# A change to a kernel

A Trainium2 kernel in raw Bass for eight cores. Each change is traced through the code before it is run; then its result is given, and at the end why.

## The inputs

From the reference program:

~~~python
kernel_name = 'mk_seq_postln_d1_jaxref_2048_860b9f'
def setup_inputs(seed: int = 0):
    np.random.seed(seed)
    _w = jnp.asarray
    def _L0_attn_setup():
        import jax, jax.numpy as jnp
        import numpy as np
        D_INNER = 2048
        D_STATE = 16
        DT_RANK = 128
        BATCH = 2
        SEQLEN = 2048
        key = jax.random.key(seed)
        ks = jax.random.split(key, 5)
        x = jax.random.normal(ks[0], (BATCH, SEQLEN, D_INNER), dtype=jnp.float32)
        x_proj_w = jax.random.normal(ks[1], (DT_RANK + 2 * D_STATE, D_INNER), dtype=jnp.float32) * (1.0 / np.sqrt(D_INNER))
        dt_proj_w = jax.random.normal(ks[2], (D_INNER, DT_RANK), dtype=jnp.float32) * (1.0 / np.sqrt(DT_RANK))
        dt_proj_b = jax.random.normal(ks[3], (D_INNER,), dtype=jnp.float32) * 0.1
        a_init = jnp.broadcast_to(jnp.arange(1, D_STATE + 1, dtype=jnp.float32)[None, :], (D_INNER, D_STATE))
        A_log = jnp.log(a_init)
        D_param = jnp.ones((D_INNER,), dtype=jnp.float32)
        return {'x': x, 'x_proj_w': x_proj_w, 'dt_proj_w': dt_proj_w, 'dt_proj_b': dt_proj_b, 'A_log': A_log, 'D_param': D_param}
    _L0_attn_in = _L0_attn_setup()
    def _L0_ffn_setup():
        import jax, jax.numpy as jnp
        import numpy as np
        EPS = 1e-07
        CURVATURE = 1.0
        MAX_NORM_RATIO = 0.99
        B, L, N, K = (4, 2048, 2048, 2048)
        def _ternary_init(key, n, k):
            rand = jax.random.normal(key, (n, k), dtype=jnp.float32)
            threshold = 0.5 * jnp.mean(jnp.abs(rand))
            return jnp.where(rand > threshold, 1.0, jnp.where(rand < -threshold, -1.0, 0.0)).astype(jnp.float32)
        key = jax.random.key(seed)
        kx, kw = jax.random.split(key)
        x = jax.random.normal(kx, (B, L, N), dtype=jnp.float32)
        weight = _ternary_init(kw, N, K)
        scale = jnp.full((K,), 1.0 / np.sqrt(N), dtype=jnp.float32)
        return {'x': x, 'weight': weight, 'scale': scale}
    _L0_ffn_in = _L0_ffn_setup()
    _d = {
        "L0_attn_x": _L0_attn_in["x"],
        "L0_attn_x_proj_w": _L0_attn_in["x_proj_w"],
        "L0_attn_dt_proj_w": _L0_attn_in["dt_proj_w"],
        "L0_attn_dt_proj_b": _L0_attn_in["dt_proj_b"],
        "L0_attn_A_log": _L0_attn_in["A_log"],
        "L0_attn_D_param": _L0_attn_in["D_param"],
        "L0_ffn_weight": _L0_ffn_in["weight"],
        "L0_ffn_scale": _L0_ffn_in["scale"],
    }
    _x0 = _d["L0_attn_x"]
    _d["L0_attn_x"] = jax.random.normal(jax.random.fold_in(jax.random.key(seed), 1), (8, 2048, 2048), dtype=_x0.dtype)
    del _x0
    return _d
~~~

## The kernel

This version passes the check below. Parts that the changes do not touch are left out, as marked.

~~~python
import numpy as np
import ml_dtypes
import concourse.bass as bass
import concourse.mybir as mybir
from concourse.bass_utils import run_bass_kernel_spmd
from contextlib import ExitStack
F32 = mybir.dt.float32
BF16 = mybir.dt.bfloat16
AF = mybir.ActivationFunctionType
ALU = mybir.AluOpType
L = 2048
DM = 2048
NST = 16
TL = 512
NCH = L // TL
NDT = DM // 128
NKT = 16
NTB = TL // 128
NP = NST // 2
STEPS = NDT * NP
NK = NCH * STEPS
NJ = NCH * NDT
END = NK + STEPS
EPS_LN = 1e-5
EPS_F = 1e-7
MAXN = 0.99
RD = 1.0 / DM
SEMS = (
# ... lines 29 to 35 left out
    "a_exp", "d1_add", "d0", "a0", "carry", "zero_col", "bc_ev", "du_ev", "sp_exp", "sp_ln", "dae", "st_ev",
    "r_ev", "mhi_ev", "mean_ev", "mrow_ev", "chi_ev", "cw_ev", "e_ev", "srr", "see", "see_v",
    "arow", "fe", "sq", "lnq", "rq",
    "nmr", "o_ev", "o_ev_v",
    "a_neg", "diag_d", "diag_h", "diag", "diag_c", "scan", "row", "row_t", "r2", "r2_t",
    "cmul", "u_h", "u",
)
TP = (1, 3, 5)
GP = (0, 2, 4, 6, 7)
NTP = len(TP)
LAST = NCH - 1
S_MEAN = 10
S_MROW = 18
S_FFN = 13
S_RT = 13
S_SRR = ((48, 52, 56, 60), (52, 54, 56, 60))
S_VAR = 62
S_SEE = ((71, 74, 77, 80), (74, 76, 78, 80))
S_V2 = (82, 83)
S_R2 = ((89, 98, 107, 116), (90, 91, 92, 93))
FFN_STEP = 5
S_BC = 90
S_DU = 106
S_XQ = (20, 30, 44, 74)
S_CAST = 4
S_SUM = 14
SUM_GAP = 7
NH = 2
LAG = 7
NR = 26
NG = 5
ROWS = ("m2", "srd", "var", "ve", "epse", "v2r", "v2", "num", "a", "w1", "d",
        "f1", "o", "om", "f2", "ff")
PER_TB = ("nm0", "nm", "mm", "bq")
PER_TB_LAST = ("nm", "mm", "bq")
AROWS = ("lnve", "rs2", "lv", "v", "w", "ld", "rd", "lo", "ro")
def n_row(c, name, tb=None):
    per = PER_TB if c < LAST else PER_TB_LAST
    base = c * (len(ROWS) + NTB * len(PER_TB)) if c < LAST else 0
    if tb is None:
        return base + ROWS.index(name) + 1
    return base + len(ROWS) + tb * len(per) + per.index(name) + 1
def n_arow(c, name):
    return c * len(AROWS) + AROWS.index(name) + 1
def n_a2(c, tb):
    return c * NTB + tb + 1
def r2_step(c, tb):
    return S_R2[c == LAST][tb]
def r2_at(k, after):
    for c in range(NCH):
        for tb in range(NTB):
            if (c + 1) * STEPS + r2_step(c, tb) + after == k:
                return c, tb
    return None
def ffn_at(st):
    n = st - S_FFN
    return min(max(2 * n, 0, 4 + FFN_STEP * (n - 2)), NKT * (NDT + 1))
def kt_done(kt):
    return next(st for st in range(STEPS) if ffn_at(st) >= 17 * (kt + 1))
def tile_u(j):
    return ("u_h", j + 1) if j < 2 else ("u", j - 1)
def gth(k):
    j, p = divmod(k, NP)
    return j * len(GP) + GP.index(p) + 1
class K:
    def build(s):
# ... lines 102 to 115 left out
        s.wbf_d = dr("wbf", [NKT, 128, NDT, 128], BF16, kind="Internal").ap()
        s.bcscr_d = dr("bcscr", [NP, 2 * TL], BF16, kind="Internal").ap()
        with ExitStack() as ctx:
            def sb(name, shape, dt):
                return ctx.enter_context(nc.sbuf_tensor(name, shape, dt))
            s.c_xpw = sb("c_xpw", [128, NDT, 160], BF16)
            s.c_dtw = sb("c_dtw", [128, DM], BF16)
# ... lines 123 to 127 left out
            s.c_scl = sb("c_scl", [128, NKT], F32)
            s.eye_b = sb("eye_b", [128, 128], BF16)
            s.avg_b = sb("avg_b", [128, 128], BF16)
            s.sel_b = sb("sel_b", [128, 1], BF16)
            s.cw_scl = sb("cw_scl", [128, 1], F32)
            s.state = sb("state", [128, NDT, NST], BF16)
            s.cw = sb("cw", [128, NKT, 128], BF16)
            s.mean_b = sb("mean_b", [128, TL], BF16)
# ... lines 136 to 139 left out
            s.x_b = sb("x_b", [128, 24, TL], BF16)
# ... lines 141 to 144 left out
            s.u_b = sb("u_b", [128, 2, TL], BF16)
# ... lines 146 to 153 left out
            s.r_b = sb("r_b", [128, NR, TL], BF16)
            s.rT = sb("rT", [128, NTB, DM], BF16)
            s.w_sl = sb("w_sl", [128, 2, NDT, 128], BF16)
            s.e_k = sb("e_k", [128, 2, TL], BF16)
            s.eT = sb("eT", [128, NTB, DM], BF16)
            s.r2_b = sb("r2_b", [128, DM], F32)
# ... lines 160 to 165 left out
            pa = ctx.enter_context(nc.psum_tensor("pa", [128, 2048], F32))
            pb = ctx.enter_context(nc.psum_tensor("pb", [128, 2048], F32))
# ... lines 168 to 172 left out
            s.sem = {nm: ctx.enter_context(nc.semaphore(nm)) for nm in SEMS}
# ... lines 174 to 178 left out
            block.vector(s.vector_program)
        return nc
    def x_slot(s, j):
        return s.x_b[:, j % 24, :]
    def r2(s, c, tb):
        return s.r2_late[tb] if c == LAST else s.r2_b[:]
    def t(s, name):
        names = ("mean", "srr", "see", "r2sum", "r2sq", "lnq", "rq", "nmr",
                 "nm", "mm", "bq", "m2", "var", "ve", "epse", "lnve", "rs2",
                 "v2r", "v2", "lv", "v", "w", "num", "a", "d", "ld", "rd",
                 "f1", "o", "om", "lo", "ro", "f2", "ff", "srd", "w1",
                 "nm0")
        return s.tok[:, names.index(name), :]
    def sync_program(s, e):
        S = s.sem
# ... lines 194 to 199 left out
        s.sync_ut(e, 1)
        for p in GP:
            s.sync_crep(e, 0, p)
        for k in range(END):
            c, st = divmod(k, STEPS)
            j, p = divmod(k, NP)
            if c > 0 and st in (2, 3):
                s.load_w(e, c * NKT + st - 2)
            for kt in range(2, NKT):
                if c > 0 and st == kt_done(kt - 2):
                    s.load_w(e, c * NKT + kt)
            if k < NK and p - 1 in TP:
                s.sync_ht(e, j, TP.index(p - 1))
            if p == 3 and 2 <= j + 1 < NJ:
                s.sync_ut(e, j + 1)
            if st == S_BC + 6 and c + 1 < NCH:
                s.sync_bc(e, c + 1)
            if c + 1 < NCH and st - (STEPS - 1) in GP:
                s.sync_crep(e, c + 1, st - (STEPS - 1))
            if 1 <= c < NCH and st + 1 in GP:
                s.sync_crep(e, c, st + 1)
            for g in range(NKT):
                if k == S_SUM - 4 + SUM_GAP * g:
                    s.load_w(e, g)
            if c > 0:
                s.sync_tokens(e, c - 1, st)
            if r2_at(k, 6):
                s.sync_out(e, *r2_at(k, 6))
        e.wait_ge(S["out_st"], NCH * NTB * 16)
    def sync_tokens(s, e, c, st):
        S = s.sem
        i, off = divmod(st - S_RT, 2)
        if off == 0 and 0 <= i < NDT:
            s.sync_rt(e, c, i)
        for kt in range(NKT):
            if st == kt_done(kt):
                n = c * NKT + kt
                e.wait_ge(S["e_ev"], n + 1)
                if kt == 0 and c > 0:
                    e.wait_ge(S["sq"], c * NTB)
                e.dma_start_transpose(
                    out=s.eT[:, :, kt * 128:(kt + 1) * 128],
                    in_=s.e_k[:, n % 2, :]
                ).then_inc(S["et1" if n % 2 else "et0"], 16)
    def sync_out(s, e, c, tb):
        S = s.sem
        row = c * TL + tb * 128
        if c == LAST and tb >= 2:
            e.wait_ge(S["o_ev_v"], tb - 1)
        else:
            e.wait_ge(S["o_ev"], c * NTB + tb + 1)
        e.dma_start(out=s.out_d[row:row + 128, :], in_=s.r2(c, tb)
                    ).then_inc(S["out_st"], 16)
    def sync_ht(s, e, j, w):
        S = s.sem
        k = j * NP + TP[w]
        e.wait_ge(S["scan"], k + 1)
        if j > 0:
            e.wait_ge(S["yt_mm"], (j - 1) * NTP + w + 1)
        e.dma_start_transpose(
            out=s.hT[:, w, :, :],
            in_=s.h[:, TP[w], :, :].rearrange("p n t -> p (n t)")
        ).then_inc(S["ht%d" % w], 16)
    def sync_bc(s, e, c):
        S = s.sem
# ... lines 265 to 276 left out
    def sync_crep(s, e, c, p):
        S = s.sem
        if p == 0:
            e.wait_ge(S["bc_scr"], (c + 1) * 16)
        if c > 0:
            e.wait_ge(S["cmul"], gth(c * STEPS - NP + p))
        e.dma_start(
            out=s.C_rep[:, GP.index(p), :, :].rearrange("q n t -> q (n t)"),
            in_=s.bcscr_d[p:p + 1, :].broadcast_to([128, 2 * TL])
        ).then_inc(S["crep%d" % p], 16)
    def sync_ut(s, e, j):
        S = s.sem
        e.wait_ge(S[tile_u(j)[0]], tile_u(j)[1])
        if j >= 3:
            e.wait_ge(S["b_mm"], (j - 2) * NP)
        e.dma_start_transpose(out=s.uT[:, j % 3, :, :],
                              in_=s.u_b[:, j % 2, :]
                              ).then_inc(S["ut%d" % (j % 3)], 16)
    def sync_rt(s, e, c, i):
        S = s.sem
        e.wait_ge(S["r_ev"], c * NDT + i + 1)
        if i == 0 and c > 0:
            e.wait_ge(S["r2"], c * NTB)
        e.dma_start_transpose(
            out=s.rT[:, :, i * 128:(i + 1) * 128],
            in_=s.r_b[:, (c * NDT + i) % NR, :]).then_inc(S["rt_in"], 16)
    def load_w(s, e, g):
        S = s.sem
        if g < NKT:
            e.wait_ge(S["wc%d" % (g % 2)], (g // 2 + 1) * 16)
        if g >= 2:
            e.wait_ge(S["ffn_mm"], g - 1)
        e.dma_start(out=s.w_sl[:, g % 2, :, :], in_=s.wbf_d[g % NKT]
                    ).then_inc(S["w1" if g % 2 else "w0"], 16)
    def gpsimd_program(s, e):
        S = s.sem
        e.dma_start(out=s.c_xpw[:], in_=s.xpw_d).then_inc(S["xpw_in"], 16)
        for q in range(4):
            s.gpsimd_x(e, 0, q)
        e.dma_start(out=s.c_dtw[:], in_=s.dtw_d).then_inc(S["dtw_in"], 16)
        for p in range(NH, NP):
            s.diag_b(e, 0, p, S["diag"])
        for w in range(NTP):
            s.diag_c(e, 0, w)
        for k in range(NK + S_FFN):
            c, st = divmod(k, STEPS)
            j, p = divmod(k, NP)
            if 0 < k <= NK and (k - 1) % NP in GP:
                s.gpsimd_cmul(e, k - 1)
            if p == 4 and j + 2 < NJ:
                s.tile_u(e, j + 2, S["u"])
            if p == 6 and NDT <= j + 2 < NJ:
                s.gpsimd_carry(e, j + 2)
            for g in range(NKT):
                if k == S_CAST + SUM_GAP * g:
                    if g >= 2:
                        e.wait_ge(S["wc%d" % (g % 2)], g // 2 * 16)
                    e.dma_start(out=s.wbf_d[g], in_=s.wsw_d[g]
                                ).then_inc(S["wc%d" % (g % 2)], 16)
            for q in range(4):
                if c + 1 < NCH and st == S_XQ[q]:
                    s.gpsimd_x(e, c + 1, q)
            if c + 1 < NCH and st >= STEPS - NP:
                s.diag_b(e, c + 1, st - (STEPS - NP), S["diag"])
            if 1 <= c < NCH and st + 1 in TP:
                s.diag_c(e, c, TP.index(st + 1))
            if 1 <= c <= LAST:
                s.token_values(e, c - 1, st, S["row"])
            hit = r2_at(k, 1)
            if hit and hit[0] < LAST:
                s.gpsimd_r2(e, *hit)
    def gpsimd_x(s, e, c, q):
        S = s.sem
        if c * 4 + q >= 6:
            e.wait_ge(S["d_mm"], (c * 4 + q - 6) * 4 + 4)
        j = c * NDT + q * 4
        xin = s.xT_d.rearrange("(dt p) l -> p dt l", p=128)[
            :, q * 4:q * 4 + 4, c * TL:(c + 1) * TL]
        e.dma_start(out=s.x_b[:, j % 24:j % 24 + 4, :], in_=xin
                    ).then_inc(S["xq%d" % q], 16)
    def tile_u(s, e, j, done):
        S = s.sem
        c, dt = divmod(j, NDT)
        e.wait_ge(S["sp_ln"], j + 1)
        if dt % 4 == 0:
            e.wait_ge(S["xq%d" % (dt // 4)], (c + 1) * 16)
        if j >= 2:
            e.wait_ge(S["ut%d" % ((j - 2) % 3)], ((j - 2) // 3 + 1) * 16)
        e.tensor_tensor(s.u_b[:, j % 2, :], s.delta[:, j % 3, :],
                        s.x_slot(j), ALU.mult).then_inc(done, 1)
    def gpsimd_carry(s, e, j):
        S = s.sem
        e.wait_ge(S["a0"], j - NDT + 1)
        e.wait_ge(S["st_ev"], (j - NDT) * 2 + 2)
        if j - NDT >= 3:
            e.wait_ge(S["b_mm"], (j - 2) * NP)
        e.tensor_tensor(
            s.carry[:, j % 3, :], s.a0_f[:],
            s.state[:, j % NDT, :].rearrange("p (q n) -> p q n", n=2)[
                :, :, 1], ALU.mult).then_inc(S["carry"], 1)
    def gpsimd_cmul(s, e, k):
        S = s.sem
        c, st = divmod(k, STEPS)
        p = k % NP
        g = gth(k) - 1
        if st < NP:
            e.wait_ge(S["crep%d" % p], (c + 1) * 16)
        e.wait_ge(S["scan"], k + 1)
        if g >= NG:
            e.wait_ge(S["y_mm"], g - NG + 1)
        e.tensor_tensor(s.g[:, g % NG, :, :], s.h[:, p, :, :],
                        s.C_rep[:, GP.index(p), :, :], ALU.mult
                        ).then_inc(S["cmul"], 1)
    def diag_b(s, e, c, p, done):
        S = s.sem
        e.wait_ge(S["bct_in"], (c + 1) * 16)
        if c > 0:
            e.wait_ge(S["b_mm"], c * STEPS - NP + p + 1)
        e.tensor_tensor(
            s.diagB[:, p, :, :, :],
            s.eye_b[:].unsqueeze(1).unsqueeze(2).broadcast_to(
                [128, NTB, 2, 128]),
            s.bcT[:, :, 2 * p:2 * p + 2].unsqueeze(3).broadcast_to(
                [128, NTB, 2, 128]), ALU.mult).then_inc(done, 1)
    def diag_c(s, e, c, w):
        S = s.sem
        n = NST + 2 * TP[w]
        if c > 0:
            e.wait_ge(S["yt_mm"], (c * NDT - 1) * NTP + w + 1)
        e.tensor_tensor(
            s.diagC[:, w, :, :, :],
            s.eye_b[:].unsqueeze(1).unsqueeze(2).broadcast_to(
                [128, NTB, 2, 128]),
            s.bcT[:, :, n:n + 2].unsqueeze(3).broadcast_to(
                [128, NTB, 2, 128]), ALU.mult).then_inc(S["diag_c"], 1)
    def token_values(s, e, c, st, row):
        S = s.sem
        t = s.t
        tt, ts = e.tensor_tensor, e.tensor_scalar
        def after(name):
            e.wait_ge(row, n_row(c, name))
# ... lines 418 to 447 left out
        if st == S_V2[c == LAST] + 4:
            e.wait_ge(S["arow"], n_arow(c, "rd"))
            tt(t("f1"), t("num"), t("rd"), ALU.mult).then_inc(row, 1)
            after("f1")
            tt(t("o"), t("f1"), t("v"), ALU.mult).then_inc(row, 1)
            after("o")
            ts(t("om"), t("o"), EPS_F, None, ALU.max).then_inc(row, 1)
        if st == S_V2[c == LAST] + 6:
            e.wait_ge(S["arow"], n_arow(c, "ro"))
            ts(t("f2"), t("ro"), MAXN, 1.0, ALU.mult, ALU.min
               ).then_inc(row, 1)
            after("f2")
            tt(t("ff"), t("f1"), t("f2"), ALU.mult).then_inc(row, 1)
    def token_mean(s, e, c, tb, row):
        t = s.t
        tt = e.tensor_tensor
        col = slice(tb, tb + 1)
        e.wait_ge(row, n_row(c, "nm", tb))
        tt(t("mm")[:, col], t("nm")[:, col], t("nm")[:, col], ALU.mult
           ).then_inc(row, 1)
        e.wait_ge(row, n_row(c, "mm", tb))
        tt(t("bq")[:, col], t("epse")[:, col], t("mm")[:, col],
           ALU.subtract).then_inc(row, 1)
    def gpsimd_r2(s, e, c, tb):
        S = s.sem
        t = s.t
        row = S["row"]
        col = slice(tb, tb + 1)
        n = c * NTB + tb
        e.wait_ge(S["fe"], n + 1)
        if n > 0:
            e.wait_ge(S["out_st"], n * 16)
        e.tensor_tensor(s.r2_b[:], s.eT[:, tb, :], s.rT[:, tb, :], ALU.add
                        ).then_inc(S["r2"], 1)
        e.tensor_scalar(t("nm0")[:, col], t("r2sum")[:, col], -RD, None,
                        ALU.mult).then_inc(row, 1)
        e.wait_ge(row, n_row(c, "nm0", tb))
        e.tensor_tensor(t("nm")[:, col], t("nm0")[:, col],
                        t("mean")[:, col], ALU.subtract).then_inc(row, 1)
        s.token_mean(e, c, tb, row)
    def vector_r2(s, e, tb):
        S = s.sem
        t = s.t
        row = S["row_t"]
        col = slice(tb, tb + 1)
        if tb == 0:
            e.wait_ge(row, n_row(LAST, "ff"))
            e.wait_ge(S["out_st"], LAST * NTB * 16)
        e.scalar_tensor_tensor(
            s.r2(LAST, tb), s.eT[:, tb, :], t("ff")[:, col], s.rT[:, tb, :],
            ALU.mult, ALU.add, accum_out=t("r2sum")[:, col]
        ).then_inc(S["r2_t"], 1)
        e.wait_ge(S["r2_t"], tb + 1)
        e.tensor_scalar(t("nm")[:, col], t("r2sum")[:, col], -RD, None,
                        ALU.mult).then_inc(row, 1)
        s.token_mean(e, LAST, tb, row)
    def tensor_program(s, e):
        S = s.sem
# ... lines 506 to 513 left out
        s.dpre_mm(e, 0, s.ps_f(1))
        e.wait_ge(S["bc_ev"], 1)
        s.dpre_mm(e, 1, s.ps_m)
        e.wait_ge(S["const_in"], 80)
        e.wait_ge(S["memsets"], 8)
        e.wait_ge(S["diag_d"], NDT)
        for k in range(-1, END):
            c, st = divmod(k, STEPS)
            j, p = divmod(k, NP)
            if p == 0 and 2 <= j + 2 < NJ:
                s.tensor_dpre(e, j + 2)
            if 0 <= k + 1 < NK:
                s.tensor_b(e, k + 1)
# ... lines 527 to 529 left out
                s.tensor_y(e, k - LAG)
            if (k - LAG) % NP in TP:
                s.tensor_yt(e, k - LAG)
            if k >= 0:
                s.tensor_misc(e, k, c, st)
                s.tensor_ffn(e, k, c, st)
    def bc_mm(s, e, c, dt):
        e.matmul(s.ps_bc, s.c_xpw[:, dt, 128:160], s.x_slot(c * NDT + dt),
                 start=(dt == 0), stop=(dt == NDT - 1)
                 ).then_inc(s.sem["bc_mm"], 1)
    def du_mm(s, e, c, dt, out):
        e.matmul(out, s.c_xpw[:, dt, 0:128], s.x_slot(c * NDT + dt),
                 start=(dt == 0), stop=(dt == NDT - 1)
                 ).then_inc(s.sem["du_mm"], 1)
    def dpre_mm(s, e, j, out):
        dt = j % NDT
        e.matmul(out, s.c_dtw[:, dt * 128:(dt + 1) * 128], s.du_b[:],
                 start=True, stop=True).then_inc(s.sem["dpre_mm"], 1)
    def tensor_dpre(s, e, j):
        S = s.sem
        c, dt = divmod(j - 2, NDT)
        e.wait_ge(S["sp_exp"], j)
        if dt == 2 and c > 0:
            e.wait_ge(S["mean_ev"], c)
        if dt == 3 and c > 0:
            e.wait_ge(S["mrow_ev"], c)
# ... lines 556 to 560 left out
    def tensor_y(s, e, k):
        S = s.sem
# ... lines 563 to 565 left out
        if p == 0 and j > 0:
            e.wait_ge(S["r_ev"], j)
        g = gth(k) - 1
        e.wait_ge(S["cmul"], g + 1)
# ... lines 570 to 576 left out
    def tensor_yt(s, e, k):
        S = s.sem
# ... lines 579 to 585 left out
        for tb in range(NTB):
            for n in range(2):
                mm = e.matmul(s.ps_y[:, tb * 128:(tb + 1) * 128],
                              s.hT[:, w, n * NTB + tb, :],
                              s.diagC[:, w, tb, n, :], start=False,
                              stop=False, skip_group_check=True)
        mm.then_inc(S["yt_mm"], 1)
    def tensor_b(s, e, k):
        S = s.sem
        c = k // STEPS
        j, p = divmod(k, NP)
        if p == 0:
            e.wait_ge(S["ut%d" % (j % 3)], (j // 3 + 1) * 16)
        if j % NDT == 0:
            if c == 0 and p < NH:
# ... lines 601 to 605 left out
        for tb in range(NTB):
# ... lines 607 to 611 left out
            if tb == 0 and c > 0:
                if p == 0:
                    e.wait_ge(S["carry"], j - NDT + 1)
                e.matmul(s.ps_b[:, k % 2, 1, 0:1], s.eye_b[:],
                         s.carry[:, j % 3, p:p + 1], start=False, stop=True,
                         skip_group_check=True)
        mm.then_inc(S["b_mm"], 1)
    def tensor_misc(s, e, k, c, st):
        S = s.sem
        if 1 <= c <= NCH and S_MEAN <= st < S_MEAN + 4:
            if st == S_MEAN:
                e.wait_ge(S["sp_exp"], min(k // NP + 3, NJ))
            for dt in range((st - S_MEAN) * 4, (st - S_MEAN) * 4 + 4):
                j = (c - 1) * NDT + dt
                e.wait_ge(S["r_ev"], j + 1)
                e.matmul(s.ps_m, s.avg_b[:], s.r_b[:, j % NR, :],
                         start=(dt == 0), stop=(dt == NDT - 1)
                         ).then_inc(S["mean_mm"], 1)
        if 1 <= c <= NCH and st == S_MROW:
            e.wait_ge(S["mean_ev"], c)
            e.wait_ge(S["sp_exp"], min(k // NP + 3, NJ))
            for tb in range(NTB):
                e.matmul(s.ps_m[:, tb:tb + 1],
                         s.mean_b[:, tb * 128:(tb + 1) * 128],
                         s.sel_b[:, 0:1], start=True, stop=True,
                         skip_group_check=True).then_inc(S["mrow_mm"], 1)
        if c + 1 < NCH and S_BC <= st < S_BC + 4:
            if st == S_BC:
                e.wait_ge(S["sp_exp"], k // NP + 3)
                for q in range(4):
                    e.wait_ge(S["xq%d" % q], (c + 2) * 16)
            for dt in range((st - S_BC) * 4, (st - S_BC) * 4 + 4):
                s.bc_mm(e, c + 1, dt)
        if c + 1 < NCH and S_DU <= st < S_DU + 4:
            if st == S_DU:
                e.wait_ge(S["sp_exp"], k // NP + 3)
            for dt in range((st - S_DU) * 4, (st - S_DU) * 4 + 4):
                s.du_mm(e, c + 1, dt, s.ps_m)
    def tensor_ffn(s, e, k, c, st):
        S = s.sem
        if c == 0 and st >= S_SUM and (st - S_SUM) % SUM_GAP == 0:
            g = (st - S_SUM) // SUM_GAP
            if g < NKT:
                if g >= 2:
                    e.wait_ge(S["cw_ev"], g - 1)
                e.wait_ge(S["w1" if g % 2 else "w0"], (g // 2 + 1) * 16)
                for dt in range(NDT):
                    mm = e.matmul(s.ps_f(g)[:, 0:128], s.avg_b[:],
                                  s.w_sl[:, g % 2, dt, :], start=(dt == 0),
                                  stop=(dt == NDT - 1))
                    if dt == NDT - 1:
                        mm.then_inc(S["ffn_mm"], 1)
        if not (1 <= c <= NCH and st >= S_FFN):
            return
        for m in range(ffn_at(st), ffn_at(st + 1)):
            kt, i = divmod(m, NDT + 1)
            g = c * NKT + kt
            if i == 0:
                if g - 2 >= NKT:
                    e.wait_ge(S["e_ev"], g - 2 - NKT + 1)
                else:
                    e.wait_ge(S["cw_ev"], NKT)
                e.wait_ge(S["w1" if g % 2 else "w0"], (g // 2 + 1) * 16)
            if i < NDT:
                e.matmul(s.ps_f(g), s.w_sl[:, g % 2, i, :],
                         s.r_b[:, ((c - 1) * NDT + i) % NR, :],
                         start=(i == 0), stop=False)
                continue
            if kt == 0:
                e.wait_ge(S["mean_ev"], c)
            e.matmul(s.ps_f(g), s.cw[:, kt, :], s.mean_b[:], start=False,
                     stop=True).then_inc(S["ffn_mm"], 1)
    def scalar_program(s, e):
        S = s.sem
        act = e.activation
        e.wait_ge(S["const_in"], 80)
        act(s.c_A[:], s.c_A[:], AF.Exp).then_inc(S["a_exp"], 1)
        act(s.c_D1[:], s.c_dp[:], AF.Identity, bias=1.0
            ).then_inc(S["d1_add"], 1)
        s.scalar_bc(e, 0)
        e.wait_ge(S["du_mm"], NDT)
        act(s.du_b[:], s.ps_f(0), AF.Copy).then_inc(S["du_ev"], 1)
        s.scalar_sp_exp(e, 0, s.ps_f(1))
        s.scalar_sp_ln(e, 0)
        s.scalar_sp_exp(e, 1, s.ps_m)
        s.scalar_sp_ln(e, 1)
        e.wait_ge(S["a_neg"], 1)
        e.wait_ge(S["memsets"], 8)
        s.scalar_dae(e, 0)
        s.scalar_dae(e, 1)
        for k in range(END):
            c, st = divmod(k, STEPS)
            j, p = divmod(k, NP)
            if k + 2 < NK:
                s.scalar_dae(e, k + 2)
            if p == 1 and j + 2 < NJ:
                s.scalar_sp_exp(e, j + 2, s.ps_m)
            if p == 2 and j + 2 < NJ:
                s.scalar_sp_ln(e, j + 2)
            if p == 3 and NDT <= j + 2 < NJ:
                s.scalar_first(e, j + 2)
            if p == 1 and 1 <= j <= NJ - NDT:
                s.scalar_state(e, j - 1, 1)
            if p == 5 and j < NJ - NDT:
                s.scalar_state(e, j, 0)
            if p == LAG and 1 <= j <= NJ:
                s.scalar_r(e, j - 1)
            if st == S_BC + 4 and c + 1 < NCH:
                s.scalar_bc(e, c + 1)
            if st == S_DU + 4 and c + 1 < NCH:
                e.wait_ge(S["du_mm"], (c + 2) * NDT)
                e.wait_ge(S["dpre_mm"], (c + 1) * NDT)
                act(s.du_b[:], s.ps_m, AF.Copy).then_inc(S["du_ev"], 1)
            if c == 0 and st >= S_SUM + 2 and (st - S_SUM - 2) % SUM_GAP == 0:
                g = (st - S_SUM - 2) // SUM_GAP
                if g < NKT:
                    e.wait_ge(S["ffn_mm"], g + 1)
                    act(s.cw[:, g, :], s.ps_f(g)[:, 0:128], AF.Copy,
                        scale=s.cw_scl[:, 0:1]).then_inc(S["chi_ev"], 1)
            if c > 0:
                s.scalar_tokens(e, c - 1, st)
            s.scalar_r2(e, k)
    def scalar_bc(s, e, c):
        S = s.sem
        e.wait_ge(S["bc_mm"], (c + 1) * NDT)
        if c > 0:
            e.wait_ge(S["bct_in"], c * 16)
            e.wait_ge(S["bc_scr"], c * 16)
        e.activation(s.bc32[:], s.ps_bc, AF.Copy).then_inc(S["bc_ev"], 1)
    def scalar_sp_exp(s, e, j, src):
        S = s.sem
        e.wait_ge(S["dpre_mm"], j + 1)
        if j >= 3:
            e.wait_ge(S[tile_u(j - 3)[0]], tile_u(j - 3)[1])
            e.wait_ge(S["dae"], (j - 2) * NP)
        dt = j % NDT
        e.activation(s.delta[:, j % 3, :], src, AF.Exp, bias=s.c_dtb[:, dt:dt + 1]
                     ).then_inc(S["sp_exp"], 1)
    def scalar_sp_ln(s, e, j):
        S = s.sem
        e.wait_ge(S["sp_exp"], j + 1)
        e.activation(s.delta[:, j % 3, :], s.delta[:, j % 3, :], AF.Ln, bias=1.0
                     ).then_inc(S["sp_ln"], 1)
    def scalar_dae(s, e, k):
        S = s.sem
# ... lines 757 to 767 left out
    def scalar_first(s, e, j):
        S = s.sem
# ... lines 770 to 782 left out
    def scalar_state(s, e, j, half):
        S = s.sem
        e.wait_ge(S["scan"], j * NP + 4 * half + 4)
        q = 4 * half
        e.activation(
            s.state[:, j % NDT, 2 * q:2 * q + 8],
            s.h[:, q:q + 4, :, TL - 1:TL].rearrange("p q n t -> p (q n t)"),
            AF.Copy).then_inc(S["st_ev"], 1)
    def scalar_r(s, e, j):
        S = s.sem
        e.wait_ge(S["d_mm"], j + 1)
        if j >= NR:
            old = (j - NR) // NDT
            e.wait_ge(S["ffn_mm"], (old + 2) * NKT)
            e.wait_ge(S["rt_in"], (old + 1) * NDT * 16)
        e.activation(s.r_b[:, j % NR, :], s.ps_y, AF.Copy
                     ).then_inc(S["r_ev"], 1)
    def scalar_tokens(s, e, c, st):
        S = s.sem
        act = e.activation
        t = s.t
        def after(name):
            e.wait_ge(S["arow"], n_arow(c, name))
        def after_row(name, tb=None):
            e.wait_ge(S["row" if c < LAST else "row_t"], n_row(c, name, tb))
        if st == S_MEAN + 4:
            e.wait_ge(S["mean_mm"], (c + 1) * NDT)
            e.wait_ge(S["ffn_mm"], (c + 1) * NKT)
            act(s.mean_b[:], s.ps_m, AF.Copy).then_inc(S["mhi_ev"], 1)
        if st == S_MROW + 1:
            e.wait_ge(S["mrow_mm"], (c + 1) * NTB)
            if c > 0:
                e.wait_ge(S["row"], n_row(c - 1, "var"))
            act(t("mean"), s.ps_m[:, 0:NTB], AF.Copy
                ).then_inc(S["mrow_ev"], 1)
        for kt in range(NKT):
            if st == kt_done(kt):
                n = c * NKT + kt
                e.wait_ge(S["ffn_mm"], n + NKT + 1)
                if n >= 2:
                    e.wait_ge(S["et1" if n % 2 else "et0"], n // 2 * 16)
                act(s.e_k[:, n % 2, :], s.ps_f(n), AF.Copy,
                    scale=s.c_scl[:, kt:kt + 1]).then_inc(S["e_ev"], 1)
        for tb in range(NTB):
            col = slice(tb, tb + 1)
            n = c * NTB + tb
            if st == S_SRR[c == LAST][tb]:
                if tb == 0:
                    e.wait_ge(S["rt_in"], (c + 1) * NDT * 16)
                    if c > 0:
                        e.wait_ge(S["out_st"], c * NTB * 16)
# ... lines 834 to 836 left out
                act(s.r2_b[:], s.rT[:, tb, :], AF.Square,
                    accum_out=t("srr")[:, col]).then_inc(S["srr"], 1)
            if st == S_SEE[c == LAST][tb] and not (c == LAST and tb >= 2):
                if tb == 0:
                    e.wait_ge(S["et0"], (c + 1) * NKT // 2 * 16)
                    e.wait_ge(S["et1"], (c + 1) * NKT // 2 * 16)
                    e.wait_ge(S["srr"], (c + 1) * NTB)
                else:
                    e.wait_ge(S["see"], n)
                act(s.r2_b[:], s.eT[:, tb, :], AF.Square,
                    accum_out=t("see")[:, col]).then_inc(S["see"], 1)
        if st == S_VAR + 1:
            after_row("ve")
# ... lines 850 to 865 left out
        if st == S_V2[c == LAST] + 5:
            after_row("om")
            act(t("lo"), t("om"), AF.Ln).then_inc(S["arow"], 1)
            after("lo")
            act(t("ro"), t("lo"), AF.Exp, scale=-1.0).then_inc(S["arow"], 1)
    def scalar_r2(s, e, k):
        S = s.sem
        act = e.activation
        t = s.t
        def after_row(c, name, tb=None):
            e.wait_ge(S["row" if c < LAST else "row_t"], n_row(c, name, tb))
        hit = r2_at(k, 0)
        if hit and hit[0] < LAST:
            c, tb = hit
            after_row(c, "ff")
            act(s.eT[:, tb, :], s.eT[:, tb, :], AF.Copy,
                scale=t("ff")[:, tb:tb + 1],
                accum_out=t("r2sum")[:, tb:tb + 1]).then_inc(S["fe"], 1)
        if r2_at(k, 3):
            s.scalar_r2sq(e, *r2_at(k, 3))
        if r2_at(k, 4):
            c, tb = r2_at(k, 4)
            col = slice(tb, tb + 1)
            n = n_a2(c, tb)
            after_row(c, "bq", tb)
            e.wait_ge(S["sq"], n)
            act(t("lnq")[:, col], t("r2sq")[:, col], AF.Ln, scale=RD,
                bias=t("bq")[:, col]).then_inc(S["lnq"], 1)
            e.wait_ge(S["lnq"], n)
            act(t("rq")[:, col], t("lnq")[:, col], AF.Exp, scale=-0.5
                ).then_inc(S["rq"], 1)
            e.wait_ge(S["rq"], n)
            act(t("nmr")[:, col], t("nm")[:, col], AF.Copy,
                scale=t("rq")[:, col]).then_inc(S["nmr"], 1)
        hit = r2_at(k, 5)
        if hit and not (hit[0] == LAST and hit[1] >= 2):
            c, tb = hit
            col = slice(tb, tb + 1)
            e.wait_ge(S["nmr"], n_a2(c, tb))
            act(s.r2(c, tb), s.r2(c, tb), AF.Identity,
                scale=t("rq")[:, col], bias=t("nmr")[:, col]
                ).then_inc(S["o_ev"], 1)
    def scalar_r2sq(s, e, c, tb):
        S = s.sem
        if c < LAST:
            e.wait_ge(S["r2"], c * NTB + tb + 1)
        else:
            e.wait_ge(S["r2_t"], tb + 1)
        e.activation(s.eT[:, tb, :], s.r2(c, tb), AF.Square,
                     accum_out=s.t("r2sq")[:, tb:tb + 1]
                     ).then_inc(S["sq"], 1)
    def vector_program(s, e):
        S = s.sem
        e.memset(s.dae_x[:, :, 1, 0:1], 0.0).then_inc(S["zero_col"], 1)
        e.memset(s.avg_b[:], RD).then_inc(S["memsets"], 1)
        e.memset(s.sel_b[:], 0.0).then_inc(S["memsets"], 1)
        e.memset(s.cw_scl[:], 0.0).then_inc(S["memsets"], 1)
        e.wait_ge(S["memsets"], 3)
        for q in (0, 32):
            e.memset(s.sel_b[q:q + 1, :], 1.0).then_inc(S["memsets"], 1)
        for q in (0, 32, 64):
            e.memset(s.cw_scl[q:q + 1, :], -float(DM)
# ... lines 928 to 941 left out
        for k in range(END):
# ... lines 943 to 953 left out
            if c > 0 and st == S_MEAN + 5:
                e.wait_ge(S["mhi_ev"], c)
                e.tensor_tensor(s.mean_b[32:33, :], s.ps_m[32:33, :],
                                s.mean_b[32:33, :], ALU.subtract
                                ).then_inc(S["mean_ev"], 1)
            if c == NCH:
                s.vector_last(e, st)
    def vector_last(s, e, st):
        S = s.sem
        t = s.t
        for tb in (2, 3):
            if st == S_SEE[1][tb]:
                if tb == 2:
                    e.wait_ge(S["et0"], NCH * NKT // 2 * 16)
                    e.wait_ge(S["et1"], NCH * NKT // 2 * 16)
                else:
                    e.wait_ge(S["see_v"], 1)
                e.scalar_tensor_tensor(
                    s.junk_late, s.eT[:, tb, :], 1.0, s.eT[:, tb, :],
                    ALU.mult, ALU.mult, accum_out=t("see")[:, tb:tb + 1]
                ).then_inc(S["see_v"], 1)
        s.token_values(e, LAST, st, S["row_t"])
        hit = r2_at(NK + st, 2)
        if hit and hit[0] == LAST:
            s.vector_r2(e, hit[1])
        for tb in (2, 3):
            if st == r2_step(LAST, tb) + 5:
                col = slice(tb, tb + 1)
                e.wait_ge(S["nmr"], n_a2(LAST, tb))
                e.tensor_scalar(s.r2(LAST, tb), s.r2(LAST, tb),
                                t("rq")[:, col], t("nmr")[:, col],
                                ALU.mult, ALU.add).then_inc(S["o_ev_v"], 1)
    def vector_scan(s, e, k):
        S = s.sem
        c = k // STEPS
        j, p = divmod(k, NP)
        if p % 4 == 0 and j > 0:
            e.wait_ge(S["st_ev"], min(j - 1, NJ - NDT - 1) * 2 + p // 4 + 1)
        if k >= NP and p in TP:
            e.wait_ge(S["ht%d" % TP.index(p)], j * 16)
# ... lines 994 to 1006 left out
_NC = None
def kernel(L0_attn_x, L0_attn_x_proj_w, L0_attn_dt_proj_w, L0_attn_dt_proj_b,
# ... lines 1009 to 1029 left out
    if _NC is None:
        _NC = K().build()
# ... lines 1032 to 1043 left out
~~~

## The check

Each version is built for the chip and then run in the instruction-level simulator with its race detector on. The run must end, and the outputs must be finite and agree with the reference within bounds. A version can fail by a data race, a semaphore race, a deadlock, NaN or inf, wrong values, a read of memory that it has not written, or a refusal by the build. The simulator fills memory that was never written with NaN and refuses most reads of bytes that still belong to an earlier tile. The race detector takes semaphore waits and drains, with what follows from them, as order. Queue order serves between TensorE's matmuls and transposes, except in the row-tile case below; on another engine it does not order a compute instruction's write after an earlier compute instruction's read, whatever the distance. It also counts as data races, when nothing orders them, two engines on one PSUM bank and 32-partition quadrant, reads included; two matmuls from different row tiles of one tiling mode into one bank and quadrant; and two Pool instructions in which different Q7 cores both read or both write the same 16 partitions, the cores being counted from each operand's start partition. A wait on an engine's compute instruction covers its earlier compute instructions. Most reads of SBUF or PSUM bytes last written under another tensor's name are refused, padding included.

## Change 1, to the kernel above

~~~diff
--- before.py
+++ after.py
@@ -39,6 +39,7 @@
     "nmr", "o_ev", "o_ev_v",
     "a_neg", "diag_d", "diag_h", "diag", "diag_c", "scan", "row", "row_t", "r2", "r2_t",
     "cmul", "u_h", "u",
+    "part_mm", "part_ev", "wr0", "wr1", "wr2", "wr3", "e_ev_v", "o_ev_p",
 )
 TP = (1, 3, 5)
 GP = (0, 2, 4, 6, 7)
@@ -52,6 +53,9 @@
 S_VAR = 62
 S_SEE = ((71, 74, 77, 80), (74, 76, 78, 80))
 S_V2 = (82, 83)
+RT_LAST = (119, 119, 120, 120, 121, 121, 123, 123, 125, 125, 127, 127, 128,
+           128, 129, 136)
+S_WR = 100
 S_R2 = ((89, 98, 107, 116), (90, 91, 92, 93))
 FFN_STEP = 5
 S_BC = 90
@@ -62,6 +66,8 @@
 SUM_GAP = 7
 NH = 2
 LAG = 7
+P_FFN = 72
+P_STEP = 3
 NR = 26
 NG = 5
 ROWS = ("m2", "srd", "var", "ve", "epse", "v2r", "v2", "num", "a", "w1", "d",
@@ -92,6 +98,19 @@
     return min(max(2 * n, 0, 4 + FFN_STEP * (n - 2)), NKT * (NDT + 1))
 def kt_done(kt):
     return next(st for st in range(STEPS) if ffn_at(st) >= 17 * (kt + 1))
+def partial_tiles():
+    tiles = []
+    for kt in range(NKT):
+        st = P_FFN + sum(tiles) // P_STEP
+        tiles.append(min((st - 16) // NP + 1, NDT - 2))
+    return tiles
+PART = partial_tiles()
+def part_at(st):
+    return min(max(P_STEP * (st - P_FFN), 0), sum(PART))
+def part_done(kt):
+    return P_FFN - (-sum(PART[:kt + 1]) // P_STEP)
+def mean_last(dt):
+    return max(107 + dt, NP * dt + 17)
 def tile_u(j):
     return ("u_h", j + 1) if j < 2 else ("u", j - 1)
 def gth(k):
@@ -182,6 +201,27 @@
         return s.x_b[:, j % 24, :]
     def r2(s, c, tb):
         return s.r2_late[tb] if c == LAST else s.r2_b[:]
+    def part(s, kt):
+        if kt == 15:
+            return s.u_b[:].rearrange("p s t -> p (s t)").bitcast(F32)
+        if kt in (9, 10):
+            f = s.c_xpw[:].rearrange("p d r -> p (d r)").bitcast(F32)
+            return f[:, (kt - 9) * TL:(kt - 8) * TL]
+        if kt in (12, 13):
+            f = s.c_dtw[:].bitcast(F32)
+            return f[:, (kt - 12) * TL:(kt - 11) * TL]
+        q = s.part_x(kt)
+        return s.x_b[:, q:q + 2, :].rearrange("p s t -> p (s t)").bitcast(F32)
+    def part_x(s, kt):
+        return {0: 16, 1: 18, 2: 20, 3: 22, 4: 0, 5: 2, 6: 4, 7: 6, 8: 8,
+                11: 10, 14: 12}[kt]
+    def w_rest(s, kt):
+        if kt % 4 >= 2:
+            return s.w_sl[:, kt % 2, :, :]
+        q = 12 + 4 * (kt % 4)
+        return s.r_b[:, q:q + 4, :].rearrange("p s (d k) -> p (s d) k", k=128)
+    def e_last(s, kt):
+        return s.g[:, kt % NG, kt // NG % 2, :]
     def t(s, name):
         names = ("mean", "srr", "see", "r2sum", "r2sq", "lnq", "rq", "nmr",
                  "nm", "mm", "bq", "m2", "var", "ve", "epse", "lnve", "rs2",
@@ -203,11 +243,18 @@
         for k in range(END):
             c, st = divmod(k, STEPS)
             j, p = divmod(k, NP)
-            if c > 0 and st in (2, 3):
+            if 0 < c < NCH and st in (2, 3):
                 s.load_w(e, c * NKT + st - 2)
             for kt in range(2, NKT):
-                if c > 0 and st == kt_done(kt - 2):
+                if 0 < c < NCH and st == kt_done(kt - 2):
                     s.load_w(e, c * NKT + kt)
+            for kt in range(NKT):
+                if c == LAST and st == (part_done(kt - 2) if kt >= 2 else
+                                        kt_done(kt + NKT - 2)):
+                    s.load_w(e, NCH * NKT + kt)
+            if c == LAST and st == S_WR:
+                s.load_w_rest(e, 0)
+                s.load_w_rest(e, 1)
             if k < NK and p - 1 in TP:
                 s.sync_ht(e, j, TP.index(p - 1))
             if p == 3 and 2 <= j + 1 < NJ:
@@ -221,8 +268,19 @@
             for g in range(NKT):
                 if k == S_SUM - 4 + SUM_GAP * g:
                     s.load_w(e, g)
-            if c > 0:
+            if 0 < c < NCH:
                 s.sync_tokens(e, c - 1, st)
+            for i in range(NDT):
+                if k == LAST * STEPS + RT_LAST[i]:
+                    s.sync_rt(e, LAST, i)
+            if c == NCH and st == 0:
+                s.load_w_rest(e, 2)
+                s.load_w_rest(e, 3)
+            if c == NCH and st == S_FFN:
+                for kt in range(NKT):
+                    s.sync_et_last(e, kt)
+                    if kt + 4 < NKT:
+                        s.load_w_rest(e, kt + 4)
             if r2_at(k, 6):
                 s.sync_out(e, *r2_at(k, 6))
         e.wait_ge(S["out_st"], NCH * NTB * 16)
@@ -241,13 +299,24 @@
                     out=s.eT[:, :, kt * 128:(kt + 1) * 128],
                     in_=s.e_k[:, n % 2, :]
                 ).then_inc(S["et1" if n % 2 else "et0"], 16)
+    def sync_et_last(s, e, kt):
+        S = s.sem
+        n = LAST * NKT + kt
+        e.wait_ge(S["e_ev_v"], kt + 1)
+        if kt == 0:
+            e.wait_ge(S["sq"], LAST * NTB)
+        e.dma_start_transpose(
+            out=s.eT[:, :, kt * 128:(kt + 1) * 128], in_=s.e_last(kt)
+        ).then_inc(S["et1" if n % 2 else "et0"], 16)
     def sync_out(s, e, c, tb):
         S = s.sem
         row = c * TL + tb * 128
         if c == LAST and tb >= 2:
             e.wait_ge(S["o_ev_v"], tb - 1)
+        elif c == LAST - 1:
+            e.wait_ge(S["o_ev_p"], tb + 1)
         else:
-            e.wait_ge(S["o_ev"], c * NTB + tb + 1)
+            e.wait_ge(S["o_ev"], (c if c < LAST else c - 1) * NTB + tb + 1)
         e.dma_start(out=s.out_d[row:row + 128, :], in_=s.r2(c, tb)
                     ).then_inc(S["out_st"], 16)
     def sync_ht(s, e, j, w):
@@ -304,10 +373,29 @@
         S = s.sem
         if g < NKT:
             e.wait_ge(S["wc%d" % (g % 2)], (g // 2 + 1) * 16)
-        if g >= 2:
+        n = NDT
+        if g >= NCH * NKT:
+            n = PART[g % NKT]
+        if g >= NCH * NKT + 2:
+            e.wait_ge(S["part_mm"], g - NCH * NKT - 1)
+        elif g >= 2:
             e.wait_ge(S["ffn_mm"], g - 1)
-        e.dma_start(out=s.w_sl[:, g % 2, :, :], in_=s.wbf_d[g % NKT]
+        e.dma_start(out=s.w_sl[:, g % 2, 0:n, :],
+                    in_=s.wbf_d[g % NKT, :, 0:n, :]
                     ).then_inc(S["w1" if g % 2 else "w0"], 16)
+    def load_w_rest(s, e, kt):
+        S = s.sem
+        n = PART[kt]
+        if kt < 2:
+            e.wait_ge(S["ffn_mm"], NCH * NKT)
+            e.wait_ge(S["rt_in"], LAST * NDT * 16)
+        elif kt < 4:
+            e.wait_ge(S["part_mm"], NKT - 3 + kt)
+        else:
+            e.wait_ge(S["ffn_mm"], NCH * NKT + kt - 3)
+        e.dma_start(out=s.w_rest(kt)[:, n:NDT, :],
+                    in_=s.wbf_d[kt, :, n:NDT, :]
+                    ).then_inc(S["wr%d" % (kt % 4)], 16)
     def gpsimd_program(s, e):
         S = s.sem
         e.dma_start(out=s.c_xpw[:], in_=s.xpw_d).then_inc(S["xpw_in"], 16)
@@ -318,10 +406,10 @@
             s.diag_b(e, 0, p, S["diag"])
         for w in range(NTP):
             s.diag_c(e, 0, w)
-        for k in range(NK + S_FFN):
+        for k in range(NK):
             c, st = divmod(k, STEPS)
             j, p = divmod(k, NP)
-            if 0 < k <= NK and (k - 1) % NP in GP:
+            if k > 0 and (k - 1) % NP in GP:
                 s.gpsimd_cmul(e, k - 1)
             if p == 4 and j + 2 < NJ:
                 s.tile_u(e, j + 2, S["u"])
@@ -345,6 +433,10 @@
             hit = r2_at(k, 1)
             if hit and hit[0] < LAST:
                 s.gpsimd_r2(e, *hit)
+            hit = r2_at(k, 5)
+            if hit and hit[0] == LAST - 1:
+                s.gpsimd_norm(e, hit[1])
+        s.gpsimd_cmul(e, NK - 1)
     def gpsimd_x(s, e, c, q):
         S = s.sem
         if c * 4 + q >= 6:
@@ -485,6 +577,14 @@
         e.tensor_tensor(t("nm")[:, col], t("nm0")[:, col],
                         t("mean")[:, col], ALU.subtract).then_inc(row, 1)
         s.token_mean(e, c, tb, row)
+    def gpsimd_norm(s, e, tb):
+        S = s.sem
+        t = s.t
+        col = slice(tb, tb + 1)
+        e.wait_ge(S["nmr"], n_a2(LAST - 1, tb))
+        e.tensor_scalar(s.r2_b[:], s.r2_b[:], t("rq")[:, col],
+                        t("nmr")[:, col], ALU.mult, ALU.add
+                        ).then_inc(S["o_ev_p"], 1)
     def vector_r2(s, e, tb):
         S = s.sem
         t = s.t
@@ -517,7 +617,7 @@
         e.wait_ge(S["const_in"], 80)
         e.wait_ge(S["memsets"], 8)
         e.wait_ge(S["diag_d"], NDT)
-        for k in range(-1, END):
+        for k in range(-1, NK + LAG):
             c, st = divmod(k, STEPS)
             j, p = divmod(k, NP)
             if p == 0 and 2 <= j + 2 < NJ:
@@ -533,6 +633,10 @@
             if k >= 0:
                 s.tensor_misc(e, k, c, st)
                 s.tensor_ffn(e, k, c, st)
+            for dt in range(NDT - 1):
+                if k == LAST * STEPS + mean_last(dt):
+                    s.tensor_mean_last(e, dt)
+        s.tensor_rest(e)
     def bc_mm(s, e, c, dt):
         e.matmul(s.ps_bc, s.c_xpw[:, dt, 128:160], s.x_slot(c * NDT + dt),
                  start=(dt == 0), stop=(dt == NDT - 1)
@@ -618,23 +722,19 @@
         mm.then_inc(S["b_mm"], 1)
     def tensor_misc(s, e, k, c, st):
         S = s.sem
-        if 1 <= c <= NCH and S_MEAN <= st < S_MEAN + 4:
+        if 1 <= c < NCH and S_MEAN <= st < S_MEAN + 4:
             if st == S_MEAN:
-                e.wait_ge(S["sp_exp"], min(k // NP + 3, NJ))
+                e.wait_ge(S["sp_exp"], k // NP + 3)
             for dt in range((st - S_MEAN) * 4, (st - S_MEAN) * 4 + 4):
                 j = (c - 1) * NDT + dt
                 e.wait_ge(S["r_ev"], j + 1)
                 e.matmul(s.ps_m, s.avg_b[:], s.r_b[:, j % NR, :],
                          start=(dt == 0), stop=(dt == NDT - 1)
                          ).then_inc(S["mean_mm"], 1)
-        if 1 <= c <= NCH and st == S_MROW:
+        if 1 <= c < NCH and st == S_MROW:
             e.wait_ge(S["mean_ev"], c)
-            e.wait_ge(S["sp_exp"], min(k // NP + 3, NJ))
-            for tb in range(NTB):
-                e.matmul(s.ps_m[:, tb:tb + 1],
-                         s.mean_b[:, tb * 128:(tb + 1) * 128],
-                         s.sel_b[:, 0:1], start=True, stop=True,
-                         skip_group_check=True).then_inc(S["mrow_mm"], 1)
+            e.wait_ge(S["sp_exp"], k // NP + 3)
+            s.mrow_mm(e)
         if c + 1 < NCH and S_BC <= st < S_BC + 4:
             if st == S_BC:
                 e.wait_ge(S["sp_exp"], k // NP + 3)
@@ -661,7 +761,9 @@
                                   stop=(dt == NDT - 1))
                     if dt == NDT - 1:
                         mm.then_inc(S["ffn_mm"], 1)
-        if not (1 <= c <= NCH and st >= S_FFN):
+        if c == LAST:
+            s.tensor_part(e, st)
+        if not 1 <= c < NCH:
             return
         for m in range(ffn_at(st), ffn_at(st + 1)):
             kt, i = divmod(m, NDT + 1)
@@ -681,6 +783,67 @@
                 e.wait_ge(S["mean_ev"], c)
             e.matmul(s.ps_f(g), s.cw[:, kt, :], s.mean_b[:], start=False,
                      stop=True).then_inc(S["ffn_mm"], 1)
+    def mrow_mm(s, e):
+        for tb in range(NTB):
+            e.matmul(s.ps_m[:, tb:tb + 1],
+                     s.mean_b[:, tb * 128:(tb + 1) * 128],
+                     s.sel_b[:, 0:1], start=True, stop=True,
+                     skip_group_check=True).then_inc(s.sem["mrow_mm"], 1)
+    def tensor_part(s, e, st):
+        S = s.sem
+        for m in range(part_at(st), part_at(st + 1)):
+            kt = next(q for q in range(NKT) if m < sum(PART[:q + 1]))
+            i = m - sum(PART[:kt])
+            g = NCH * NKT + kt
+            if i == 0:
+                if kt < 2:
+                    e.wait_ge(S["e_ev"], LAST * NKT - 1 + kt)
+                else:
+                    e.wait_ge(S["part_ev"], kt - 1)
+                e.wait_ge(S["w1" if g % 2 else "w0"], (g // 2 + 1) * 16)
+            if i == PART[kt] - 1:
+                e.wait_ge(S["r_ev"], LAST * NDT + i + 1)
+            mm = e.matmul(s.ps_f(kt), s.w_sl[:, g % 2, i, :],
+                          s.r_b[:, (LAST * NDT + i) % NR, :],
+                          start=(i == 0), stop=(i == PART[kt] - 1))
+            if i == PART[kt] - 1:
+                mm.then_inc(S["part_mm"], 1)
+    def tensor_mean_last(s, e, dt):
+        S = s.sem
+        if dt == 0:
+            e.wait_ge(S["sp_exp"], NJ)
+        e.wait_ge(S["r_ev"], LAST * NDT + dt + 1)
+        e.matmul(s.ps_m, s.avg_b[:], s.r_b[:, (LAST * NDT + dt) % NR, :],
+                 start=(dt == 0), stop=(dt == NDT - 1)
+                 ).then_inc(S["mean_mm"], 1)
+    def tensor_rest(s, e):
+        S = s.sem
+        s.ffn_rest(e, 0, PART[0], NDT - 1)
+        s.tensor_mean_last(e, NDT - 1)
+        s.ffn_rest(e, 0, NDT - 1, NDT)
+        s.ffn_rest(e, 1, PART[1], NDT)
+        e.wait_ge(S["mean_ev"], NCH)
+        s.ffn_mean(e, 0)
+        s.ffn_mean(e, 1)
+        s.mrow_mm(e)
+        for kt in range(2, NKT):
+            s.ffn_rest(e, kt, PART[kt], NDT)
+            s.ffn_mean(e, kt)
+    def ffn_rest(s, e, kt, first, end):
+        S = s.sem
+        if first == PART[kt]:
+            if kt < 2:
+                e.wait_ge(S["part_ev"], NKT - 1 + kt)
+            else:
+                e.wait_ge(S["e_ev_v"], kt - 1)
+            e.wait_ge(S["wr%d" % (kt % 4)], (kt // 4 + 1) * 16)
+        for dt in range(first, end):
+            e.matmul(s.ps_f(kt), s.w_rest(kt)[:, dt, :],
+                     s.r_b[:, (LAST * NDT + dt) % NR, :],
+                     start=(dt == PART[kt]), stop=False)
+    def ffn_mean(s, e, kt):
+        e.matmul(s.ps_f(kt), s.cw[:, kt, :], s.mean_b[:], start=False,
+                 stop=True).then_inc(s.sem["ffn_mm"], 1)
     def scalar_program(s, e):
         S = s.sem
         act = e.activation
@@ -728,6 +891,9 @@
                     e.wait_ge(S["ffn_mm"], g + 1)
                     act(s.cw[:, g, :], s.ps_f(g)[:, 0:128], AF.Copy,
                         scale=s.cw_scl[:, 0:1]).then_inc(S["chi_ev"], 1)
+            for kt in range(NKT):
+                if k == LAST * STEPS + part_done(kt):
+                    s.scalar_part(e, kt)
             if c > 0:
                 s.scalar_tokens(e, c - 1, st)
             s.scalar_r2(e, k)
@@ -797,6 +963,23 @@
             e.wait_ge(S["rt_in"], (old + 1) * NDT * 16)
         e.activation(s.r_b[:, j % NR, :], s.ps_y, AF.Copy
                      ).then_inc(S["r_ev"], 1)
+    def scalar_part(s, e, kt):
+        S = s.sem
+        e.wait_ge(S["part_mm"], kt + 1)
+        if kt < 4:
+            e.wait_ge(S["d_mm"], LAST * NDT)
+        elif kt in (9, 10):
+            e.wait_ge(S["du_mm"], NCH * NDT)
+            e.wait_ge(S["bc_mm"], NCH * NDT)
+        elif kt in (12, 13):
+            e.wait_ge(S["dpre_mm"], NJ)
+        elif kt == 15:
+            e.wait_ge(S["ut%d" % ((NJ - 2) % 3)], ((NJ - 2) // 3 + 1) * 16)
+            e.wait_ge(S["ut%d" % ((NJ - 1) % 3)], ((NJ - 1) // 3 + 1) * 16)
+        else:
+            e.wait_ge(S["d_mm"], LAST * NDT + s.part_x(kt) + 2)
+        e.activation(s.part(kt), s.ps_f(kt), AF.Copy,
+                     scale=s.c_scl[:, kt:kt + 1]).then_inc(S["part_ev"], 1)
     def scalar_tokens(s, e, c, st):
         S = s.sem
         act = e.activation
@@ -816,7 +999,7 @@
             act(t("mean"), s.ps_m[:, 0:NTB], AF.Copy
                 ).then_inc(S["mrow_ev"], 1)
         for kt in range(NKT):
-            if st == kt_done(kt):
+            if c < LAST and st == kt_done(kt):
                 n = c * NKT + kt
                 e.wait_ge(S["ffn_mm"], n + NKT + 1)
                 if n >= 2:
@@ -898,7 +1081,7 @@
             act(t("nmr")[:, col], t("nm")[:, col], AF.Copy,
                 scale=t("rq")[:, col]).then_inc(S["nmr"], 1)
         hit = r2_at(k, 5)
-        if hit and not (hit[0] == LAST and hit[1] >= 2):
+        if hit and hit[0] != LAST - 1 and not (hit[0] == LAST and hit[1] >= 2):
             c, tb = hit
             col = slice(tb, tb + 1)
             e.wait_ge(S["nmr"], n_a2(c, tb))
@@ -961,6 +1144,17 @@
     def vector_last(s, e, st):
         S = s.sem
         t = s.t
+        if st == S_FFN + 6:
+            for kt in range(NKT):
+                e.wait_ge(S["ffn_mm"], NCH * NKT + kt + 1)
+                e.wait_ge(S["part_ev"], kt + 1)
+                if kt >= 2 * NG:
+                    old = LAST * NKT + kt - 2 * NG
+                    e.wait_ge(S["et1" if old % 2 else "et0"],
+                              (old // 2 + 1) * 16)
+                e.scalar_tensor_tensor(
+                    s.e_last(kt), s.ps_f(kt), s.c_scl[:, kt:kt + 1],
+                    s.part(kt), ALU.mult, ALU.add).then_inc(S["e_ev_v"], 1)
         for tb in (2, 3):
             if st == S_SEE[1][tb]:
                 if tb == 2:
~~~

### Trace

1. The hunks in order.
- SEMS gains eight names. RT_LAST, S_WR, P_FFN and P_STEP are new.
- `partial_tiles`, `part_at`, `part_done` and `mean_last` form a schedule.
- `part`, `part_x`, `w_rest` and `e_last` are views of u_b, c_xpw, c_dtw, x_b, w_sl, r_b and g.
- Sync: loads g=64..79 are partial, the rest of each weight comes on wr0..wr3, last-chunk rT transposes follow RT_LAST, and `sync_et_last` uses et0/et1.
- `sync_out` takes chunk 2 from o_ev_p and renumbers o_ev.
- GpSimd: the loop ends at NK with a trailing cmul, and `gpsimd_norm` rewrites r2_b.
- Tensor: the loop ends at NK+LAG. `tensor_part`, `tensor_mean_last` and `tensor_rest` use ps_f and ps_m.
- Scalar: `scalar_part` is added, the last chunk's e_k is removed, and the chunk 2 norm is removed.
- Vector: sixteen `scalar_tensor_tensor` at c=4, st=19 write g.

2. The schedule by hand. kt0 starts at st 72, (72-16)//8+1 = 8 tiles. PART = 8,8,8,9,9,9,10,10,10,11,11,12,12,13,13,14, sum 167. `part_done(15)` = 72+56 = 128, and `part_at(128)` = min(168,167) = 167, so tensor step 127 issues the last one. kt15 needs r_ev 48+14 = 62, made at scalar step 8*13+15 = 119, and it starts at 123. No cycle there.

3. Partial weight loads. kt_done(14)=66 and kt_done(15)=69. g=64 waits ffn_mm 63, which covers g=62 in slot 0. g=66 waits `part_mm` 1, the reader of g=64; g=79 waits 14, the reader of g=77. The matmul behind each count first waited for its own w0/w1 load, so only one load per semaphore is in flight. Closed by `e.wait_ge(S["part_mm"], g - NCH * NKT - 1)`.

4. Rest weights. kt 0 and 1 go into r_b slots 12..15 and 16..19. The last chunk's r tiles 48..63 sit in slots 22..25 and 0..11. The old tiles 38..45 are released by ffn_mm 64 and rt_in 48*16. kt2 waits part_mm 15 and kt3 waits 16, the last users of the w_sl slots. kt4 waits ffn_mm 65, which is kt0's `ffn_mean`; kt15 waits 76, which is kt11's. Each wr semaphore has one DMA in flight.

5. Do the fp32 partials overwrite live data? kt0..3 use x_b slots 16..23 (tiles 40..47) after d_mm 48. kt4 uses slots 0,1 after d_mm 50, and kt14 uses slots 12,13 after d_mm 62. kt9,10 take 1024 of c_xpw's 1280 fp32 words after all du_mm and bc_mm. kt12,13 take all 1024 of c_dtw after dpre_mm 64. kt15 takes u_b after ut2 at 21*16 and ut0 at 22*16, tiles 62 and 63. All keep their tensor names. Vector reads each only after `part_ev` kt+1.

6. PSUM. Part kt0 waits e_ev 47 and kt1 waits 48, the preceding evictions by parity; kt2 waits part_ev 1. Rest kt0 waits part_ev 15, kt1 waits 16, and kt2 waits e_ev_v 1. The mean in ps_m begins at step 107 with sp_exp 64, produced at step 105. Its dt=14 falls at 129, inside the loop's end of 134, and dt=15 is in `tensor_rest`. `mrow_mm` follows mean_ev 4. ps_f's definition and the r2_late and junk_late lines are left out; nothing is concluded about them.

7. GpSimd norm. It waits nmr, which follows sq, the Square read of r2_b. The output DMA waits o_ev_p and the next `gpsimd_r2` waits out_st. The last o_ev values are 8+1 and 8+2, matching the eight from chunks 0 and 1. The trailing cmul for k=511 is the one formerly issued at k=512. Scalar's later rewrite of rq and nmr follows its out_st 12*16 wait. Closed.

8. rT. i=0 at step 119 waits r2 12, issued at GpSimd step 117; r_ev for i=15 comes at scalar 135, before 136. The wait on rt_in that comes after the last of these transposes wants the full 64*16, with nothing further issued. Closed.

9. The g ring for E. Vector writes `e_last(kt)`; kt=0 waits ffn_mm 65, which PE issues after every y matmul, so the old g readers are done. kt=10 reuses kt=0's half slot: 10%5=0, 10//5%2=0. It waits, with old = 48, `e.wait_ge(S["et1" if old % 2 else "et0"], (old // 2 + 1) * 16)`, that is et0 >= 400. Chunks 0..2 contributed 24*16 = 384. Which DMAs can supply the next 16? Sync runs `sync_et_last(kt)` for kt=0,2,4,6,8, all on et0, each waiting `e_ev_v` kt+1, and kt=0 also sq 12. By the time vector stands at kt=10, e_ev_v is 10, so all five may be issued.

10. Does anything make kt=2's transpose follow kt=0's completion? Between them sync waits for ffn_mm 65+kt in `load_w_rest`, and for e_ev_v. Vector kt=2 waits ffn_mm 67 and part_ev 3. PE kt=2 waits wr2 and e_ev_v 1. None of these waits on et0. The sq wait guards only eT's old contents. Being on one SP queue does not help: the Trainium skill page "DMA: Bandwidth & Descriptors" says completion is not FIFO per issuing engine, and that two DMAs in flight on one semaphore let an earlier wait be filled by the later one's engine completions.

11. Comparison with the removed path. There, scalar wrote e_k n only after et(n-2) had reached `n // 2 * 16`, and the transpose n waited e_ev n+1. So one DMA per et semaphore was in flight, and the count named one transpose. The new ring is ten deep but kept two semaphores. et0 >= 400 can be met by parts of kt=0's and kt=2's increments. The same holds for kt=11 on et1 (old=49, 400, with kt=1,3,5,7,9), and up to kt=15 (old=53, 27*16 = 432). The final et0/et1 waits at 512 want every increment and are sound.

12. Consequence. Vector could overwrite `g[:, 0, 0, :]` while the kt=0 transpose still reads it, so a data race sits behind the ambiguous wait. The ambiguous wait itself comes first.

13. Remaining places. `sync_et_last(0)` waits sq 12, so eT's old readers and the Square writes are finished. The vector operation has one PSUM input, one SBUF input and a bf16 SBUF output, which is legal. No deadlock: sync issues kt=0's transpose before vector reaches kt=10, and load kt+4 needs only ffn kt.

14. Weighing. Scheduling, capacity of the views, banks and arithmetic close. The one open fault is the intermediate wait on et0/et1 with up to five DMAs in flight on each, which nothing orders. The forecast is a semaphore race at vector's kt=10 wait, with the write-after-read race on g as its companion.

Verdict before the run: it fails with a semaphore race (chance of passing: 12 in 100).

### Result

The version passed the check. It also gave the right result on a Trainium2 chip.

## Why change 1 passed

A near version deadlocked:

~~~text
DeadlockException: Deadlock detected!
simulate(): machine quiescent with 5 timeline(s) still parked — deadlock:
  Core 0: PE is stuck at I-12975 (EventSemaphore, just before kernel.py:841): part_ev (Sem183) is 15 and must be >= 16. Everything found on this core that adds to it has run; ACT I-16279 (Activation, kernel.py:981) is the last in program order.
  Core 0: SP is stuck at I-1325 (EventSemaphore, just before kernel.py:308): e_ev_v (Sem188) is 0 and must be >= 1. DVE I-18624 (TensorScalarPtr, kernel.py:1155) would add 1, but comes 2 instructions after I-18622, where DVE is stuck; 15 more instructions would add to it.
[cut]
~~~

From that version to this one:

~~~diff
--- before.py
+++ after.py
@@ -893,5 +893,5 @@
                         scale=s.cw_scl[:, 0:1]).then_inc(S["chi_ev"], 1)
             for kt in range(NKT):
-                if c == LAST and st == part_done(kt):
+                if k == LAST * STEPS + part_done(kt):
                     s.scalar_part(e, kt)
             if c > 0:
~~~

The place that could most easily break is the eviction of the last partial tile. PART sums to 167, so `part_done(15)` is 72 + 56 = 128, equal to STEPS. Within chunk LAST, `st` ends at 127. The near version's `if c == LAST and st == part_done(kt)` is therefore never true for kt=15. This version tests `k == LAST * STEPS + part_done(kt)`, which is 512, and the scalar loop runs to END = 640, so `scalar_part(e, 15)` is issued.

The message matches. PE waits for part_ev 16, the wait of `ffn_rest` for kt=1 (`NKT - 1 + kt`), while part_ev is 15 and every increment found has run. `ffn_mean(e, 0)` comes after that wait. The DVE block is likely the ffn_mm >= 65 wait, two instructions before its first `scalar_tensor_tensor`, and SP waits for that operation's e_ev_v. The deciding rule, from the code, is that a step equal to STEPS belongs to the next chunk.

The matmuls were not lost: at st=127 `part_at(128)` already gives 167.

The shared et0/et1 counts did not fail in the check or on the chip. The skill page says that a count shared by DMAs in flight can pass early; here the weight loads on the same queue supply an order, as the hindsight below shows.

The trace in hindsight. Steps 9 to 12 produced the wrong forecast. They took the page's rule on DMAs sharing a semaphore as what the check would report at `(old // 2 + 1) * 16`. The number 400 holds, and sync may have issued five transposes on et0 by then, but they need not all be unfinished. Steps 10, 11, 12 and 14 missed the wr loads. Vector's kt=10 waits for ffn_mm 75, so PE has passed its kt=10 wait on wr2 for `load_w_rest(10)`, which SP issues after `sync_et_last(6)`. The check reported nothing; which rule let it through is not printed. By the page, each SDMA engine's semaphore write lands only after every earlier write from that engine. The load has 128 partitions on both sides and so uses all 16 engines, so its full count implies that transposes 0 to 6 have landed. The same chain covers every kt from 10 to 15, because the load for kt follows transpose kt-4 and the reuse needs only kt-10. Step 11's early pass, step 12's overwrite and step 14's "nothing orders" are therefore false by the page.

Step 2 found `part_done(15)` = 128 and wrote "No cycle there" after looking at the matmuls and the r_ev they need, not at the eviction. Step 6 quoted part_ev 16, and step 13 declared no deadlock, without a trip through the scalar condition that produces the sixteenth increment. No step visited `k == LAST * STEPS + part_done(kt)`; comparing 128 with STEPS would have shown it to be the delicate line and that it holds.

To carry over. When a schedule helper returns a step for work spread over chunks, evaluate its last value against the chunk length and check that each engine's loop condition still reaches it, then count the increments against the largest wait.
